# A change to a kernel

A Trainium2 kernel in Tile. Each change is traced through the code before it is run; then its result is given, and at the end why.

## The inputs

The reference program's inputs, by name, type and shape:

~~~text
x: float32 [32, 64, 256]
cond_1024: float32 [32, 256]
L0_cond_W: float32 [256, 512]
L0_cond_b: float32 [256]
L0_cond_alpha: float32 [256]
L0_ffn_W_A: float32 [8, 64, 256]
L0_ffn_W_B: float32 [8, 512, 64]
L0_ffn_W_up: float32 [8, 512, 256]
L0_ffn_W_down: float32 [8, 256, 512]
L1_cond_Wx: float32 [256, 256]
L1_cond_Wh: float32 [256, 256]
L1_cond_b: float32 [256]
L1_ffn_w1: float32 [1024, 256]
L1_ffn_w2: float32 [256, 1024]
~~~

## The kernel

This version passes the check below.

~~~python
from contextlib import ExitStack
import concourse.bass as bass
import concourse.tile as tile
from concourse import mybir
from concourse._compat import with_exitstack
from concourse.masks import make_identity
F32 = mybir.dt.float32
BF = mybir.dt.bfloat16
I32 = mybir.dt.int32
U32 = mybir.dt.uint32
AF = mybir.ActivationFunctionType
ALU = mybir.AluOpType
AX = mybir.AxisListType
PSUM = bass.MemoryType.PSUM
DRAM = bass.MemoryType.DRAM
SP = mybir.EngineType.SP
P = 128
B, T, D = 32, 64, 256
KC = D // P
TB = 256
NB = B * T // TB
NS = TB // B
TT = TB // P
E, R, F = 8, 64, 512
FC = F // P
REG = B * T
NT = (2 * B * T - E) // P + E
ROWS = E * REG + E * P
FC_R = 512
WBC = F // 2
WAC = KC * P
HID = 1024
HC = HID // P
EPS = 1e-5
MAGIC = 1.5 * 2.0**23
@with_exitstack
def two_layer_kernel(
    ctx: ExitStack,
    tc: tile.TileContext,
    x_tok: bass.AP,
    x_t: bass.AP,
    cond_t: bass.AP,
    w_c: bass.AP,
    b_c: bass.AP,
    alpha: bass.AP,
    w_a: bass.AP,
    w_b: bass.AP,
    w_up: bass.AP,
    w_dn: bass.AP,
    w_x: bass.AP,
    w_h: bass.AP,
    b_h: bass.AP,
    w1: bass.AP,
    w2: bass.AP,
    out: bass.AP,
):
    nc = tc.nc
    const = ctx.enter_context(tc.tile_pool(name="const", bufs=1))
    keep = ctx.enter_context(tc.tile_pool(name="keep", bufs=1))
    blk = ctx.enter_context(tc.tile_pool(name="blk", bufs=3))
    work = ctx.enter_context(tc.tile_pool(name="work", bufs=3))
    small = ctx.enter_context(tc.tile_pool(name="small", bufs=4))
    wts_p = ctx.enter_context(tc.tile_pool(name="wts_p", bufs=3))
    dram = ctx.enter_context(tc.tile_pool(name="dram", bufs=1, space=DRAM))
    ps_s = ctx.enter_context(tc.tile_pool(name="ps_s", bufs=1, space=PSUM))
    ps_g = ctx.enter_context(tc.tile_pool(name="ps_g", bufs=1, space=PSUM))
    ps_u = ctx.enter_context(tc.tile_pool(name="ps_u", bufs=1, space=PSUM))
    ps_m = ctx.enter_context(tc.tile_pool(name="ps_m", bufs=4, space=PSUM))
    def load(ap, tag, eng=None):
        t = const.tile(list(ap.shape), F32, tag=tag, name=tag)
        (eng or nc.sync).dma_start(out=t, in_=ap)
        return t
    xT, xtok = {}, {}
    def load_xT(k):
        xT[k] = blk.tile([P, KC, TB], F32, tag="xT", name=f"xT{k}")
        nc.sync.dma_start(out=xT[k], in_=x_t[:, k])
    wc = load(w_c, "wc")
    load_xT(0)
    condT = load(cond_t, "condT", nc.gpsimd)
    bc = load(b_c, "bc", nc.gpsimd)
    al = load(alpha, "al", nc.gpsimd)
    load_xT(1)
    wa = load(w_a, "wa")
    wx = load(w_x, "wx")
    wh = load(w_h, "wh")
    bh = load(b_h, "bh")
    w1f = load(w1, "w1f")
    w2f = load(w2, "w2f")
    ident = const.tile([P, P], F32, tag="ident", name="ident")
    make_identity(nc, ident)
    ident_b = const.tile([P, P], BF, tag="identb", name="ident_b")
    nc.vector.tensor_copy(ident_b, ident)
    ones = const.tile([P, TB], F32, tag="ones", name="ones")
    nc.gpsimd.memset(ones, 1.0)
    ones_b = const.tile([P, P], BF, tag="onesb", name="ones_b")
    nc.gpsimd.memset(ones_b, 1.0)
    before_f = const.tile([P, P], F32, tag="before_f", name="before_f")
    nc.gpsimd.affine_select(
        out=before_f, in_=ones[:, 0:P], pattern=[[1, P]], compare_op=ALU.is_gt,
        fill=0.0, base=0, channel_multiplier=-1,
    )
    before = const.tile([P, P], BF, tag="before", name="before")
    nc.vector.tensor_copy(before, before_f)
    half = const.tile([P, 2], F32, tag="half", name="half")
    nc.gpsimd.memset(half, 0.5)
    eid = const.tile([P, E], F32, tag="eid", name="eid")
    ebase = const.tile([P, E], F32, tag="ebase", name="ebase")
    for e in range(E):
        nc.gpsimd.memset(eid[:, e : e + 1], float(e))
        nc.gpsimd.memset(ebase[:, e : e + 1], float(e * REG))
    tno = const.tile([1, NT], F32, tag="tno", name="tno")
    for i in range(NT):
        nc.gpsimd.memset(tno[:, i : i + 1], float(i))
    leak1 = const.tile([P, KC], F32, tag="leak1", name="leak1")
    nc.vector.tensor_scalar(leak1, al, -1.0, 1.0, ALU.mult, ALU.add)
    leak = const.tile([P, KC, B], F32, tag="leak", name="leak")
    nc.vector.tensor_copy(leak, leak1.unsqueeze(2).to_broadcast([P, KC, B]))
    xg_rows = dram.tile([ROWS, D], F32, tag="xg_rows", name="xg_rows")
    yg_rows = dram.tile([NT * P, D], F32, tag="yg_rows", name="yg_rows")
    zero = const.tile([P, FC_R // P * D], F32, tag="zero", name="zero")
    nc.vector.memset(zero, 0.0)
    parts = xg_rows[0 : E * REG, :].rearrange("(e c p r) d -> c p e (r d)", e=E, p=P, r=FC_R // P)
    clears = [
        nc.scalar.dma_start(
            out=parts[c], in_=zero.unsqueeze(1).to_broadcast([P, E, FC_R // P * D])
        )
        for c in range(REG // FC_R)
    ]
    for r0 in range(E * REG, ROWS, FC_R):
        nc.scalar.dma_start(
            out=xg_rows[r0 : r0 + FC_R, :].rearrange("(p r) d -> p (r d)", p=P), in_=zero
        )
    w_ab = dram.tile([E, P, WBC + WAC], F32, tag="w_ab", name="w_ab")
    for par in range(2):
        for h in range(2):
            nc.scalar.dma_start(
                out=w_ab[par::2, h * R : (h + 1) * R, 0:WBC].rearrange("q r f -> r q f"),
                in_=w_b[par * R : (par + 1) * R, :, h * WBC : (h + 1) * WBC],
            )
    for kc in range(KC):
        for h in range(2):
            c0 = WBC + kc * P + h * R
            nc.scalar.dma_start(
                out=w_ab[:, :, c0 : c0 + R].rearrange("e p r -> p e r"),
                in_=wa[:, kc, :].rearrange("p (e r) -> p e r", e=E),
            )
    hs, hs2 = {}, {}
    def prefill(pst, w, w0, bias, src):
        for c in range(KC):
            cols = slice(c * P, (c + 1) * P)
            nc.tensor.matmul(
                pst[:, c, :], bias[0:1, cols], ones[0:1, :],
                start=(c == 0), stop=False, skip_group_check=True,
            )
            for kc in range(KC):
                nc.tensor.matmul(
                    pst[:, c, :], w[:, w0 + kc, cols], src[:, kc, :],
                    start=False, stop=(kc == KC - 1), skip_group_check=True,
                )
    def recur(pst, w, hp, t):
        s = slice(t * B, (t + 1) * B)
        for c in range(KC):
            for kc in range(KC):
                nc.tensor.matmul(
                    pst[:, c, s], w[:, kc, c * P : (c + 1) * P], hp[:, kc, :],
                    start=False, stop=(kc == KC - 1), skip_group_check=True,
                )
    def scan1(k):
        pst = ps_s.tile([P, KC, TB], F32, tag="s1", name=f"s1_{k}")
        prefill(pst, wc, KC, bc, xT[k])
        hs[k] = blk.tile([P, KC, TB], F32, tag="hs", name=f"hs{k}")
        for t in range(NS):
            s = slice(t * B, (t + 1) * B)
            if t:
                hp = hs[k][:, :, (t - 1) * B : t * B]
            else:
                hp = hs[k - 1][:, :, TB - B : TB] if k else condT
            v = small.tile([P, KC, B], F32, tag="v", name="v")
            nc.gpsimd.tensor_tensor(v, hp, leak, ALU.mult)
            recur(pst, wc, hp, t)
            g = small.tile([P, KC, B], F32, tag="g", name="g")
            nc.scalar.activation(g, pst[:, :, s], AF.Sigmoid)
            gz = small.tile([P, KC, B], F32, tag="gz", name="gz")
            nc.vector.tensor_tensor(gz, g, xT[k][:, :, s], ALU.mult)
            pre = small.tile([P, KC, B], F32, tag="pre", name="pre")
            nc.vector.tensor_tensor(pre, gz, v, ALU.add)
            nc.scalar.activation(hs[k][:, :, s], pre, AF.Tanh)
            yield
    taken = keep.tile([P, E], BF, tag="taken", name="taken")
    nc.gpsimd.memset(taken, 0.0)
    sels = keep.tile([P, NB * TT, 2, E], F32, tag="sels", name="sels")
    slot_f = keep.tile([P, NB * TT, 2], F32, tag="slot_f", name="slot_f")
    wts = {}
    scatters = []
    def route(k):
        for tt in range(TT):
            n = k * TT + tt
            cols = slice(tt * P, (tt + 1) * P)
            pg = ps_m.tile([P, E * R], F32, tag="m", name="pg")
            for kc in range(KC):
                nc.tensor.matmul(
                    pg, hs[k][:, kc, cols], wa[:, kc, :],
                    start=(kc == 0), stop=(kc == KC - 1),
                )
            sq = work.tile([P, E, R], F32, tag="sq", name="sq", bufs=2)
            nc.scalar.activation(sq, pg.rearrange("p (e r) -> p e r", e=E), AF.Square)
            sc = small.tile([P, E], F32, tag="sc", name="sc")
            nc.vector.tensor_reduce(sc, sq, AX.X, ALU.add)
            yield
            pt = ps_m.tile([P, D], F32, tag="m", name="pth")
            for c in range(KC):
                nc.tensor.transpose(pt[:, c * P : (c + 1) * P], hs[k][:, c, cols], ident)
            htok = work.tile([P, D], F32, tag="htok", name="htok")
            nc.scalar.activation(htok, pt, AF.Copy)
            top = small.tile([P, E], F32, tag="top", name="top")
            nc.vector.max(top, sc)
            best = small.tile([P, E], U32, tag="best", name="best")
            nc.vector.max_index(best, top, sc)
            bestf = small.tile([P, 2], F32, tag="bestf", name="bestf")
            nc.vector.tensor_copy(bestf, best[:, 0:2])
            sel = sels[:, n]
            for i in range(2):
                nc.vector.tensor_scalar(sel[:, i, :], eid, bestf[:, i : i + 1], None, ALU.is_equal)
            both = small.tile([P, E], BF, tag="both", name="both")
            nc.vector.tensor_tensor(both, sel[:, 0, :], sel[:, 1, :], ALU.add)
            pr = ps_m.tile([P, E], F32, tag="m", name="prk")
            nc.tensor.matmul(pr, before, both, start=True, stop=False)
            nc.tensor.matmul(pr, ones_b, taken, start=False, stop=True)
            nc.vector.tensor_tensor(taken, taken, both, ALU.add)
            yield
            row = small.tile([P, E], F32, tag="row", name="row")
            nc.vector.tensor_tensor(row, pr, ebase, ALU.add)
            mine = small.tile([P, 2, E], F32, tag="mine", name="mine")
            for i in range(2):
                nc.vector.tensor_tensor(mine[:, i, :], sel[:, i, :], row, ALU.mult)
            nc.vector.tensor_reduce(slot_f[:, n], mine, AX.X, ALU.add)
            slot = small.tile([P, 2], I32, tag="slot", name="slot")
            nc.vector.tensor_copy(slot, slot_f[:, n])
            for i in range(2):
                s = nc.gpsimd.indirect_dma_start(
                    out=xg_rows[:, :],
                    out_offset=bass.IndirectOffsetOnAxis(ap=slot[:, i : i + 1], axis=0),
                    in_=htok[:, :], in_offset=None,
                    bounds_check=E * REG - 1, oob_is_err=True,
                )
                for other in scatters:
                    tc.declare_no_dep(s.ins, other.ins, reason="rows of their own")
                for c, other in enumerate(clears):
                    if c * FC_R >= (k + 1) * TB:
                        tc.declare_no_dep(s.ins, other.ins, reason="rows out of reach so far")
                scatters.append(s)
            root = small.tile([P, 2], F32, tag="root", name="root")
            nc.gpsimd.tensor_tensor(root, top[:, 0:2], half, ALU.pow)
            dif = small.tile([P, 2], F32, tag="dif", name="dif")
            nc.vector.tensor_tensor(dif[:, 0:1], root[:, 0:1], root[:, 1:2], ALU.subtract)
            nc.vector.tensor_tensor(dif[:, 1:2], root[:, 1:2], root[:, 0:1], ALU.subtract)
            wts[n] = keep.tile([P, 2], F32, tag=f"wts{n}", name=f"wts{n}")
            nc.scalar.activation(wts[n], dif, AF.Sigmoid)
            yield
    table = keep.tile([1, 2, NT], I32, tag="table", name="table")
    yrow = keep.tile([P, NB * TT, 2], I32, tag="yrow", name="yrow")
    def make_table():
        pc = ps_m.tile([P, E], F32, tag="m", name="pc")
        nc.tensor.matmul(pc, ones_b, taken, start=True, stop=True)
        te = small.tile([P, E], F32, tag="te", name="te")
        nc.vector.tensor_scalar(te, pc, 1.0 / P, 0.5 - 0.5 / P, ALU.mult, ALU.add)
        nc.vector.tensor_scalar(te, te, MAGIC, -MAGIC, ALU.add, ALU.add)
        cum = small.tile([P, E], F32, tag="cum", name="cum")
        nc.vector.tensor_tensor_scan(cum, ones[:, 0:E], te, 0.0, ALU.mult, ALU.add)
        step = small.tile([1, E], F32, tag="step", name="step")
        nc.vector.tensor_scalar(step, te[0:1, :], -float(P), float(REG), ALU.mult, ALU.add)
        past = small.tile([1, NT, E], F32, tag="past", name="past")
        nc.vector.tensor_tensor(
            past, cum[0:1, :].unsqueeze(1).to_broadcast([1, NT, E]),
            tno.unsqueeze(2).to_broadcast([1, NT, E]), ALU.is_le,
        )
        tab = small.tile([1, 2, NT], F32, tag="tab", name="tab")
        nc.vector.tensor_reduce(tab[:, 0, :], past, AX.X, ALU.add)
        nc.vector.tensor_tensor(past, past, step.unsqueeze(1).to_broadcast([1, NT, E]), ALU.mult)
        nc.vector.tensor_reduce(tab[:, 1, :], past, AX.X, ALU.add)
        nc.vector.scalar_tensor_tensor(
            tab[:, 1, :], tno, float(P), tab[:, 1, :], ALU.mult, ALU.add
        )
        nc.vector.tensor_scalar(tab[:, 0, :], tab[:, 0, :], float(E - 1), None, ALU.min)
        nc.vector.tensor_copy(table, tab)
        gap = small.tile([P, E], F32, tag="gap", name="gap")
        nc.vector.tensor_tensor(gap, cum, te, ALU.subtract)
        nc.vector.scalar_tensor_tensor(gap, gap, float(P), ebase, ALU.mult, ALU.subtract)
        shift = small.tile([P, NB * TT * 2, E], F32, tag="shift", name="shift", bufs=1)
        nc.vector.tensor_tensor(
            shift, sels.rearrange("p n i e -> p (n i) e"),
            gap.unsqueeze(1).to_broadcast([P, NB * TT * 2, E]), ALU.mult,
        )
        moved = small.tile([P, NB * TT * 2], F32, tag="moved", name="moved", bufs=1)
        nc.vector.tensor_reduce(moved, shift, AX.X, ALU.add)
        nc.vector.tensor_tensor(
            yrow.rearrange("p n i -> p (n i)"), moved,
            slot_f.rearrange("p n i -> p (n i)"), ALU.add,
        )
    wab, wue, wde, xg, xgT, ghT, aT, ys = {}, {}, {}, {}, {}, {}, {}, {}
    def t_load(i):
        e_i = nc.values_load(
            table[0:1, 0, i : i + 1], [SP], min_val=0, max_val=E - 1,
            skip_runtime_bounds_check_because="held to E - 1 when the table is made",
        )
        r_i = nc.values_load(
            table[0:1, 1, i : i + 1], [SP], min_val=0, max_val=ROWS - P,
            skip_runtime_bounds_check_because="tiles start in a region or in the spare one",
        )
        xg[i] = work.tile([P, D], F32, tag="xg", name=f"xg{i}")
        nc.sync.dma_start(out=xg[i], in_=xg_rows[bass.ds(r_i, P), :])
        wab[i] = wts_p.tile([P, WBC + WAC], F32, tag="wab", name=f"wab{i}")
        nc.sync.dma_start(out=wab[i], in_=w_ab[bass.ds(e_i, 1)].rearrange("o p c -> (o p) c"))
        wue[i] = wts_p.tile([P, KC, F], F32, tag="wue", name=f"wue{i}")
        nc.sync.dma_start(out=wue[i], in_=w_up[:, bass.ds(e_i, 1)].rearrange("p o k f -> p (o k) f"))
        wde[i] = wts_p.tile([P, FC, D], F32, tag="wde", name=f"wde{i}")
        nc.sync.dma_start(out=wde[i], in_=w_dn[:, bass.ds(e_i, 1)].rearrange("p o c d -> p (o c) d"))
    def t_turn(i):
        pt = ps_m.tile([P, KC, P], F32, tag="m", name="ptx")
        for c in range(KC):
            nc.tensor.transpose(pt[:, c, :], xg[i][:, c * P : (c + 1) * P], ident)
        xgT[i] = work.tile([P, KC, P], F32, tag="xgT", name=f"xgT{i}")
        nc.vector.tensor_copy(xgT[i], pt)
    def t_gh(i):
        pt = ps_m.tile([P, P], F32, tag="m", name="pgh")
        for kc in range(KC):
            nc.tensor.matmul(
                pt, wab[i][:, WBC + kc * P : WBC + (kc + 1) * P], xgT[i][:, kc, :],
                start=(kc == 0), stop=(kc == KC - 1),
            )
        ghT[i] = work.tile([P, P], F32, tag="ghT", name=f"ghT{i}")
        nc.vector.tensor_copy(ghT[i], pt)
    sls = {}
    def t_g(i):
        g = ps_g.tile([P, 2, F], F32, tag="g", name="g")
        for j in range(FC // 2):
            for h in range(2):
                rows = slice(h * R, (h + 1) * R)
                nc.tensor.matmul(
                    g[:, h, j * P : (j + 1) * P],
                    wab[i][rows, j * P : (j + 1) * P], ghT[i][rows, :],
                    start=True, stop=True,
                )
        gv = g[:, :, 0 : 2 * P]
        sg = work.tile([P, 2, 2 * P], F32, tag="sg", name="sg")
        nc.scalar.activation(sg, gv, AF.Sigmoid)
        sls[i] = work.tile([P, 2, 2 * P], F32, tag="sl", name="sl")
        nc.vector.tensor_tensor(sls[i], sg, gv, ALU.mult)
    def t_up(i):
        u = ps_u.tile([P, FC, P], F32, tag="u", name="u")
        for f in range(FC):
            for kc in range(KC):
                nc.tensor.matmul(
                    u[:, f, :], wue[i][:, kc, f * P : (f + 1) * P], xgT[i][:, kc, :],
                    start=(kc == 0), stop=(kc == KC - 1),
                )
            if f == 1:
                yield
        aT[i] = work.tile([P, FC, P], F32, tag="a", name=f"a{i}")
        nc.vector.tensor_tensor(
            aT[i], sls[i].rearrange("p h (j c) -> p (h j) c", c=P), u, ALU.mult
        )
    def t_down(i):
        y = ps_m.tile([P, D], F32, tag="m", name="y")
        for f in range(FC):
            nc.tensor.matmul(
                y, aT[i][:, f, :], wde[i][:, f, :],
                start=(f == 0), stop=(f == FC - 1),
            )
            if f == 1:
                yield
        ys[i] = work.tile([P, D], F32, tag="ys", name=f"ys{i}")
        nc.scalar.activation(ys[i], y, AF.Copy)
        nc.sync.dma_start(out=yg_rows[i * P : (i + 1) * P, :], in_=ys[i])
    def tiles(ns):
        ns = list(ns)
        for j in range(-2, len(ns) + 1):
            at = lambda d: ns[j + d] if 0 <= j + d < len(ns) else None
            if j == -2:
                t_load(ns[0])
                if len(ns) > 1:
                    t_load(ns[1])
            if at(0) is not None:
                t_g(at(0))
                yield
                yield from t_up(at(0))
                yield
            if at(1) is not None:
                t_gh(at(1))
            if at(2) is not None:
                if j + 2 > 1:
                    t_load(at(2))
                t_turn(at(2))
            yield
            if at(-1) is not None:
                yield from t_down(at(-1))
                yield
    acc = {}
    def combine(k):
        acc[k] = blk.tile([P, TT, D], F32, tag="acc", name=f"acc{k}")
        xk = blk.tile([P, TT, D], F32, tag="xtok", name=f"xtok{k}")
        nc.sync.dma_start(out=xk, in_=x_tok[:, k])
        for tt in range(TT):
            n = k * TT + tt
            for i in range(2):
                yi = work.tile([P, D], F32, tag=f"y{i}", name="yi")
                nc.gpsimd.indirect_dma_start(
                    out=yi[:, :], out_offset=None, in_=yg_rows[:, :],
                    in_offset=bass.IndirectOffsetOnAxis(ap=yrow[:, n, i : i + 1], axis=0),
                    bounds_check=NT * P - 1, oob_is_err=True,
                )
                nc.vector.scalar_tensor_tensor(
                    acc[k][:, tt, :], yi, wts[n][:, i : i + 1],
                    acc[k][:, tt, :] if i else xk[:, tt, :], ALU.mult, ALU.add,
                )
            yield
    def scan2(k):
        xn = work.tile([P, KC, TB], F32, tag="xn", name="xn", bufs=2)
        pt = ps_m.tile([P, KC, TB], F32, tag="m", name="pt")
        for c in range(KC):
            for tt in range(TT):
                nc.tensor.transpose(
                    pt[:, c, tt * P : (tt + 1) * P], acc[k][:, tt, c * P : (c + 1) * P], ident
                )
        nc.scalar.activation(xn, pt, AF.Copy)
        pst = ps_s.tile([P, KC, TB], F32, tag="s1", name=f"s2_{k}")
        prefill(pst, wx, 0, bh, xn)
        hs2[k] = blk.tile([P, KC, TB], F32, tag="hs", name=f"hs2_{k}")
        yield
        for t in range(NS):
            s = slice(t * B, (t + 1) * B)
            if t:
                hp = hs2[k][:, :, (t - 1) * B : t * B]
            else:
                hp = hs2[k - 1][:, :, TB - B : TB] if k else condT
            recur(pst, wh, hp, t)
            nc.scalar.activation(hs2[k][:, :, s], pst[:, :, s], AF.Tanh)
            yield
    wq, ws_ = {}, {}
    def quant_w(name, src):
        n1, n2 = src.shape[1], src.shape[2]
        part = small.tile([P, 1], F32, tag="part", name="part")
        nc.vector.tensor_reduce(part, src, AX.XY, ALU.add, apply_absolute_value=True)
        pm = ps_m.tile([P, 1], F32, tag="m", name="pm")
        nc.tensor.matmul(pm, ones[:, 0:P], part, start=True, stop=True)
        s = const.tile([P, 1], F32, tag=f"s_{name}", name=f"s_{name}")
        nc.vector.tensor_scalar(s, pm, 1.0 / (P * n1 * n2), EPS, ALU.mult, ALU.max)
        inv = small.tile([P, 1], F32, tag="inv", name="inv")
        nc.vector.reciprocal(inv, s)
        q = const.tile([P, n1, n2], BF, tag=f"q_{name}", name=f"q_{name}")
        nc.vector.tensor_scalar(src, src, inv, 1.0, ALU.mult, ALU.min)
        nc.vector.tensor_scalar(src, src, -1.0, MAGIC, ALU.max, ALU.add)
        nc.vector.tensor_scalar(q, src, -MAGIC, None, ALU.add)
        wq[name], ws_[name] = q, s
    def quant_x(src, n, s_w, tag):
        am = small.tile([P, 1], F32, tag=f"am{tag}", name="am")
        nc.vector.tensor_reduce(am, src, AX.X, ALU.max, apply_absolute_value=True)
        nc.vector.tensor_scalar(am, am, EPS, None, ALU.max)
        sc = small.tile([P, 1], F32, tag=f"qs{tag}", name="qs")
        nc.vector.reciprocal(sc, am)
        nc.vector.tensor_scalar(sc, sc, 127.0, None, ALU.mult)
        dq = small.tile([P, 1], F32, tag=f"dq{tag}", name="dq")
        nc.vector.tensor_scalar(dq, am, 1.0 / 127.0, s_w, ALU.mult, ALU.mult)
        r = work.tile([P, n], F32, tag=f"r{tag}", name="r", bufs=2)
        nc.vector.tensor_scalar(r, src, sc, MAGIC, ALU.mult, ALU.add)
        q = work.tile([P, n], BF, tag=f"q{tag}", name="q", bufs=2)
        nc.vector.tensor_scalar(q, r, -MAGIC, 127.0, ALU.add, ALU.min)
        return q, dq
    def turn(q, n, tag):
        pt = ps_m.tile([P, n, P], BF, tag="m", name="ptb")
        for c in range(n):
            nc.tensor.transpose(pt[:, c, :], q[:, c * P : (c + 1) * P], ident_b)
        qT = work.tile([P, n, P], BF, tag=f"qT{tag}", name="qT", bufs=2)
        nc.vector.tensor_scalar(qT, pt, -128.0, None, ALU.max)
        return qT
    def ffn2(k):
        q1T, dq1, h1 = [], [], []
        for tt in range(TT):
            pt = ps_m.tile([P, D], F32, tag="m", name="ph")
            for c in range(KC):
                nc.tensor.transpose(
                    pt[:, c * P : (c + 1) * P], hs2[k][:, c, tt * P : (tt + 1) * P], ident
                )
            q, dq = quant_x(pt, D, ws_["w1"], "a")
            dq1.append(dq)
            yield
            q1T.append(turn(q, KC, "a"))
            yield
        for tt in range(TT):
            h = work.tile([P, HID], F32, tag="h1", name="h1", bufs=2)
            for o in range(HID // 512):
                cols = slice(o * 512, (o + 1) * 512)
                pm = ps_m.tile([P, 512], F32, tag="m", name="pm1")
                for kc in range(KC):
                    nc.tensor.matmul(
                        pm, q1T[tt][:, kc, :], wq["w1"][:, kc, cols],
                        start=(kc == 0), stop=(kc == KC - 1),
                    )
                nc.scalar.activation(h[:, cols], pm, AF.Gelu, scale=dq1[tt])
            h1.append(h)
        yield
        for tt in range(TT):
            q, dq2 = quant_x(h1[tt], HID, ws_["w2"], "b")
            yield
            q2T = turn(q, HC, "b")
            yield
            po = ps_m.tile([P, D], F32, tag="m", name="po")
            for c in range(HC):
                nc.tensor.matmul(
                    po, q2T[:, c, :], wq["w2"][:, c, :],
                    start=(c == 0), stop=(c == HC - 1),
                )
            o = work.tile([P, D], F32, tag="o", name="o")
            nc.vector.scalar_tensor_tensor(o, po, dq2, acc[k][:, tt, :], ALU.mult, ALU.add)
            r0 = k * TB + tt * P
            nc.sync.dma_start(out=out[r0 : r0 + P, :], in_=o)
            yield
    def run(*gens):
        for g in gens:
            for _ in g:
                pass
    def weave(a, b):
        for _ in a:
            next(b, None)
        run(b)
    behind = iter(())
    for k in range(NB):
        if k + 2 < NB:
            load_xT(k + 2)
        weave(scan1(k), behind)
        behind = route(k)
    run(behind)
    make_table()
    quant_w("w1", w1f)
    quant_w("w2", w2f)
    run(tiles(range(NT)))
    run(combine(0))
    for k in range(NB + 1):
        ahead = iter(())
        if k < NB:
            ahead = scan2(k)
        if k + 1 < NB:
            run(combine(k + 1))
        behind = ffn2(k - 1) if k else iter(())
        weave(ahead, behind)
def _layouts(i):
    def split(a, n):
        return a.reshape(n, P, *a.shape[1:]).swapaxes(0, 1)
    xs = i["x"].transpose(1, 0, 2).reshape(B * T, D)
    return {
        "x_tok": xs.reshape(NB, TT, P, D).transpose(2, 0, 1, 3),
        "x_t": xs.reshape(NB, TB, KC, P).transpose(3, 0, 2, 1),
        "cond_t": split(i["cond_1024"].T, KC),
        "w_c": split(i["L0_cond_W"].T, 2 * KC),
        "b_c": i["L0_cond_b"].reshape(1, D),
        "alpha": i["L0_cond_alpha"].reshape(KC, P).T,
        "w_a": split(i["L0_ffn_W_A"].reshape(E * R, D).T, KC),
        "w_b": i["L0_ffn_W_B"].reshape(E // 2, 2, F, R).transpose(1, 3, 0, 2).reshape(P, E // 2, F),
        "w_up": i["L0_ffn_W_up"].reshape(E, F, KC, P).transpose(3, 0, 2, 1),
        "w_dn": i["L0_ffn_W_down"].reshape(E, D, FC, P).transpose(3, 0, 2, 1),
        "w_x": split(i["L1_cond_Wx"], KC),
        "w_h": split(i["L1_cond_Wh"], KC),
        "b_h": i["L1_cond_b"].reshape(1, D),
        "w1": split(i["L1_ffn_w1"].T, KC),
        "w2": split(i["L1_ffn_w2"].T, HC),
    }
def kernel(**inputs):
    import numpy as _np
    import concourse.bacc as _bacc
    import concourse.tile as _tile
    from concourse.bass_utils import run_bass_kernel_spmd as _run
    nc = _bacc.Bacc("TRN2", target_bir_lowering=False, num_devices=1)
    arrays, args = {}, []
    for name, a in _layouts({k: _np.asarray(v) for k, v in inputs.items()}).items():
        a = _np.ascontiguousarray(a)
        arrays[f"in_{name}_dram"] = a
        args.append(nc.dram_tensor(f"in_{name}_dram", a.shape, F32, kind="ExternalInput").ap())
    args.append(nc.dram_tensor("out_dram", (B * T, D), F32, kind="ExternalOutput").ap())
    with _tile.TileContext(nc) as tc:
        two_layer_kernel(tc, *args)
    r = _run(nc, [arrays], core_ids=[0])
    got = r.results[0]["out_dram"]
    return _np.ascontiguousarray(got.reshape(T, B, D).transpose(1, 0, 2))
~~~

## The check

Each version is built for the chip and then run in the instruction-level simulator with its race detector on. The run must end, and the outputs must be finite and agree with the reference within bounds. A version can fail by a data race, a semaphore race, a deadlock, NaN or inf, wrong values, a read of memory that it has not written, or a refusal by the build. The simulator fills memory that was never written with NaN and refuses most reads of bytes that still belong to an earlier tile. Tile gives a tile its slot at its first write; tiles of one tag take their slots in the order in which the code first writes them, while other ready work may be reordered; a deadlock over slots is found when the kernel is built.

## Change 1, to the kernel above

~~~diff
--- before.py
+++ after.py
@@ -23,12 +23,19 @@
 TT = TB // P
 E, R, F = 8, 64, 512
 FC = F // P
-REG = B * T
+NTT = NB * TT
+REG = B * T + P
 NT = (2 * B * T - E) // P + E
-ROWS = E * REG + E * P
-FC_R = 512
+ROWS = E * REG + P
+RW = D + 2
+YROWS = 2 * B * T + P
+G = 4
+GW = P // G
 WBC = F // 2
 WAC = KC * P
+AHEAD = 3
+WB = AHEAD + 2
+XB = AHEAD + 4
 HID = 1024
 HC = HID // P
 EPS = 1e-5
@@ -60,7 +67,7 @@
     blk = ctx.enter_context(tc.tile_pool(name="blk", bufs=3))
     work = ctx.enter_context(tc.tile_pool(name="work", bufs=3))
     small = ctx.enter_context(tc.tile_pool(name="small", bufs=4))
-    wts_p = ctx.enter_context(tc.tile_pool(name="wts_p", bufs=3))
+    wts_p = ctx.enter_context(tc.tile_pool(name="wts_p", bufs=WB))
     dram = ctx.enter_context(tc.tile_pool(name="dram", bufs=1, space=DRAM))
     ps_s = ctx.enter_context(tc.tile_pool(name="ps_s", bufs=1, space=PSUM))
     ps_g = ctx.enter_context(tc.tile_pool(name="ps_g", bufs=1, space=PSUM))
@@ -84,8 +91,7 @@
     wx = load(w_x, "wx")
     wh = load(w_h, "wh")
     bh = load(b_h, "bh")
-    w1f = load(w1, "w1f")
-    w2f = load(w2, "w2f")
+    w1f = load(w1, "wf", nc.gpsimd)
     ident = const.tile([P, P], F32, tag="ident", name="ident")
     make_identity(nc, ident)
     ident_b = const.tile([P, P], BF, tag="identb", name="ident_b")
@@ -105,42 +111,39 @@
     nc.gpsimd.memset(half, 0.5)
     eid = const.tile([P, E], F32, tag="eid", name="eid")
     ebase = const.tile([P, E], F32, tag="ebase", name="ebase")
-    for e in range(E):
-        nc.gpsimd.memset(eid[:, e : e + 1], float(e))
-        nc.gpsimd.memset(ebase[:, e : e + 1], float(e * REG))
     tno = const.tile([1, NT], F32, tag="tno", name="tno")
-    for i in range(NT):
-        nc.gpsimd.memset(tno[:, i : i + 1], float(i))
+    zrow = keep.tile([P, RW], F32, tag="zrow", name="zrow")
+    ezero = const.tile([P, E], F32, tag="ezero", name="ezero")
+    def more_constants():
+        nc.gpsimd.iota(eid, [[1, E]], channel_multiplier=0, allow_small_or_imprecise_dtypes=True)
+        nc.gpsimd.iota(ebase, [[REG, E]], channel_multiplier=0, allow_small_or_imprecise_dtypes=True)
+        nc.gpsimd.iota(tno, [[1, NT]], channel_multiplier=0, allow_small_or_imprecise_dtypes=True)
+        nc.gpsimd.memset(zrow, 0.0)
+        nc.gpsimd.iota(
+            zrow[:, D : D + 1].bitcast(I32), [[0, 1]], base=2 * B * T, channel_multiplier=1
+        )
+        nc.gpsimd.iota(
+            ezero, [[REG, E]], channel_multiplier=1, allow_small_or_imprecise_dtypes=True
+        )
     leak1 = const.tile([P, KC], F32, tag="leak1", name="leak1")
     nc.vector.tensor_scalar(leak1, al, -1.0, 1.0, ALU.mult, ALU.add)
     leak = const.tile([P, KC, B], F32, tag="leak", name="leak")
     nc.vector.tensor_copy(leak, leak1.unsqueeze(2).to_broadcast([P, KC, B]))
-    xg_rows = dram.tile([ROWS, D], F32, tag="xg_rows", name="xg_rows")
-    yg_rows = dram.tile([NT * P, D], F32, tag="yg_rows", name="yg_rows")
-    zero = const.tile([P, FC_R // P * D], F32, tag="zero", name="zero")
-    nc.vector.memset(zero, 0.0)
-    parts = xg_rows[0 : E * REG, :].rearrange("(e c p r) d -> c p e (r d)", e=E, p=P, r=FC_R // P)
-    clears = [
-        nc.scalar.dma_start(
-            out=parts[c], in_=zero.unsqueeze(1).to_broadcast([P, E, FC_R // P * D])
-        )
-        for c in range(REG // FC_R)
-    ]
-    for r0 in range(E * REG, ROWS, FC_R):
-        nc.scalar.dma_start(
-            out=xg_rows[r0 : r0 + FC_R, :].rearrange("(p r) d -> p (r d)", p=P), in_=zero
-        )
+    more_constants()
+    xg_rows = dram.tile([ROWS, RW], F32, tag="xg_rows", name="xg_rows")
+    yd_rows = dram.tile([YROWS, D], F32, tag="yd_rows", name="yd_rows")
+    spare = nc.sync.dma_start(out=xg_rows[E * REG : ROWS, :], in_=zrow)
     w_ab = dram.tile([E, P, WBC + WAC], F32, tag="w_ab", name="w_ab")
     for par in range(2):
         for h in range(2):
-            nc.scalar.dma_start(
+            nc.sync.dma_start(
                 out=w_ab[par::2, h * R : (h + 1) * R, 0:WBC].rearrange("q r f -> r q f"),
                 in_=w_b[par * R : (par + 1) * R, :, h * WBC : (h + 1) * WBC],
             )
     for kc in range(KC):
         for h in range(2):
             c0 = WBC + kc * P + h * R
-            nc.scalar.dma_start(
+            nc.sync.dma_start(
                 out=w_ab[:, :, c0 : c0 + R].rearrange("e p r -> p e r"),
                 in_=wa[:, kc, :].rearrange("p (e r) -> p e r", e=E),
             )
@@ -161,10 +164,12 @@
         s = slice(t * B, (t + 1) * B)
         for c in range(KC):
             for kc in range(KC):
-                nc.tensor.matmul(
-                    pst[:, c, s], w[:, kc, c * P : (c + 1) * P], hp[:, kc, :],
-                    start=False, stop=(kc == KC - 1), skip_group_check=True,
-                )
+                for j in range(G):
+                    f = c * P + j * GW
+                    nc.tensor.matmul(
+                        pst[j * GW : (j + 1) * GW, c, s], w[:, kc, f : f + GW], hp[:, kc, :],
+                        start=False, stop=(kc == KC - 1), skip_group_check=True,
+                    )
     def scan1(k):
         pst = ps_s.tile([P, KC, TB], F32, tag="s1", name=f"s1_{k}")
         prefill(pst, wc, KC, bc, xT[k])
@@ -188,9 +193,6 @@
             yield
     taken = keep.tile([P, E], BF, tag="taken", name="taken")
     nc.gpsimd.memset(taken, 0.0)
-    sels = keep.tile([P, NB * TT, 2, E], F32, tag="sels", name="sels")
-    slot_f = keep.tile([P, NB * TT, 2], F32, tag="slot_f", name="slot_f")
-    wts = {}
     scatters = []
     def route(k):
         for tt in range(TT):
@@ -210,15 +212,20 @@
             pt = ps_m.tile([P, D], F32, tag="m", name="pth")
             for c in range(KC):
                 nc.tensor.transpose(pt[:, c * P : (c + 1) * P], hs[k][:, c, cols], ident)
-            htok = work.tile([P, D], F32, tag="htok", name="htok")
-            nc.scalar.activation(htok, pt, AF.Copy)
+            htok = work.tile([P, 2, RW], F32, tag="htok", name="htok")
+            nc.gpsimd.iota(
+                htok[:, :, D].bitcast(I32), [[B * T, 2]], base=n * P, channel_multiplier=1
+            )
+            nc.scalar.activation(
+                htok[:, :, 0:D], pt.unsqueeze(1).to_broadcast([P, 2, D]), AF.Copy
+            )
             top = small.tile([P, E], F32, tag="top", name="top")
             nc.vector.max(top, sc)
             best = small.tile([P, E], U32, tag="best", name="best")
             nc.vector.max_index(best, top, sc)
             bestf = small.tile([P, 2], F32, tag="bestf", name="bestf")
             nc.vector.tensor_copy(bestf, best[:, 0:2])
-            sel = sels[:, n]
+            sel = small.tile([P, 2, E], F32, tag="sel", name="sel")
             for i in range(2):
                 nc.vector.tensor_scalar(sel[:, i, :], eid, bestf[:, i : i + 1], None, ALU.is_equal)
             both = small.tile([P, E], BF, tag="both", name="both")
@@ -233,35 +240,35 @@
             mine = small.tile([P, 2, E], F32, tag="mine", name="mine")
             for i in range(2):
                 nc.vector.tensor_tensor(mine[:, i, :], sel[:, i, :], row, ALU.mult)
-            nc.vector.tensor_reduce(slot_f[:, n], mine, AX.X, ALU.add)
             slot = small.tile([P, 2], I32, tag="slot", name="slot")
-            nc.vector.tensor_copy(slot, slot_f[:, n])
-            for i in range(2):
-                s = nc.gpsimd.indirect_dma_start(
-                    out=xg_rows[:, :],
-                    out_offset=bass.IndirectOffsetOnAxis(ap=slot[:, i : i + 1], axis=0),
-                    in_=htok[:, :], in_offset=None,
-                    bounds_check=E * REG - 1, oob_is_err=True,
-                )
-                for other in scatters:
-                    tc.declare_no_dep(s.ins, other.ins, reason="rows of their own")
-                for c, other in enumerate(clears):
-                    if c * FC_R >= (k + 1) * TB:
-                        tc.declare_no_dep(s.ins, other.ins, reason="rows out of reach so far")
-                scatters.append(s)
+            slot_f = small.tile([P, 2], F32, tag="slot_f", name="slot_f")
+            nc.vector.tensor_reduce(slot_f, mine, AX.X, ALU.add)
+            nc.vector.tensor_copy(slot, slot_f)
             root = small.tile([P, 2], F32, tag="root", name="root")
             nc.gpsimd.tensor_tensor(root, top[:, 0:2], half, ALU.pow)
             dif = small.tile([P, 2], F32, tag="dif", name="dif")
             nc.vector.tensor_tensor(dif[:, 0:1], root[:, 0:1], root[:, 1:2], ALU.subtract)
             nc.vector.tensor_tensor(dif[:, 1:2], root[:, 1:2], root[:, 0:1], ALU.subtract)
-            wts[n] = keep.tile([P, 2], F32, tag=f"wts{n}", name=f"wts{n}")
-            nc.scalar.activation(wts[n], dif, AF.Sigmoid)
-            yield
+            nc.scalar.activation(htok[:, :, D + 1], dif, AF.Sigmoid)
+            yield
+            for i in range(2):
+                scatter(htok[:, i, :], slot[:, i : i + 1])
+            yield
+    def scatter(rows, slot):
+        s = nc.gpsimd.indirect_dma_start(
+            out=xg_rows[:, :],
+            out_offset=bass.IndirectOffsetOnAxis(ap=slot, axis=0),
+            in_=rows, in_offset=None, bounds_check=E * REG - 1, oob_is_err=True,
+        )
+        for other in scatters + [spare]:
+            tc.declare_no_dep(s.ins, other.ins, reason="rows of their own")
+        scatters.append(s)
     table = keep.tile([1, 2, NT], I32, tag="table", name="table")
-    yrow = keep.tile([P, NB * TT, 2], I32, tag="yrow", name="yrow")
     def make_table():
         pc = ps_m.tile([P, E], F32, tag="m", name="pc")
         nc.tensor.matmul(pc, ones_b, taken, start=True, stop=True)
+        zslot = small.tile([P, E], I32, tag="zslot", name="zslot")
+        nc.vector.tensor_tensor(zslot, pc, ezero, ALU.add)
         te = small.tile([P, E], F32, tag="te", name="te")
         nc.vector.tensor_scalar(te, pc, 1.0 / P, 0.5 - 0.5 / P, ALU.mult, ALU.add)
         nc.vector.tensor_scalar(te, te, MAGIC, -MAGIC, ALU.add, ALU.add)
@@ -282,21 +289,10 @@
             tab[:, 1, :], tno, float(P), tab[:, 1, :], ALU.mult, ALU.add
         )
         nc.vector.tensor_scalar(tab[:, 0, :], tab[:, 0, :], float(E - 1), None, ALU.min)
+        nc.vector.tensor_scalar(tab[:, 1, :], tab[:, 1, :], float(E * REG), None, ALU.min)
         nc.vector.tensor_copy(table, tab)
-        gap = small.tile([P, E], F32, tag="gap", name="gap")
-        nc.vector.tensor_tensor(gap, cum, te, ALU.subtract)
-        nc.vector.scalar_tensor_tensor(gap, gap, float(P), ebase, ALU.mult, ALU.subtract)
-        shift = small.tile([P, NB * TT * 2, E], F32, tag="shift", name="shift", bufs=1)
-        nc.vector.tensor_tensor(
-            shift, sels.rearrange("p n i e -> p (n i) e"),
-            gap.unsqueeze(1).to_broadcast([P, NB * TT * 2, E]), ALU.mult,
-        )
-        moved = small.tile([P, NB * TT * 2], F32, tag="moved", name="moved", bufs=1)
-        nc.vector.tensor_reduce(moved, shift, AX.X, ALU.add)
-        nc.vector.tensor_tensor(
-            yrow.rearrange("p n i -> p (n i)"), moved,
-            slot_f.rearrange("p n i -> p (n i)"), ALU.add,
-        )
+        for e in range(E):
+            scatter(zrow, zslot[:, e : e + 1])
     wab, wue, wde, xg, xgT, ghT, aT, ys = {}, {}, {}, {}, {}, {}, {}, {}
     def t_load(i):
         e_i = nc.values_load(
@@ -307,7 +303,7 @@
             table[0:1, 1, i : i + 1], [SP], min_val=0, max_val=ROWS - P,
             skip_runtime_bounds_check_because="tiles start in a region or in the spare one",
         )
-        xg[i] = work.tile([P, D], F32, tag="xg", name=f"xg{i}")
+        xg[i] = wts_p.tile([P, RW], F32, tag="xg", name=f"xg{i}", bufs=XB)
         nc.sync.dma_start(out=xg[i], in_=xg_rows[bass.ds(r_i, P), :])
         wab[i] = wts_p.tile([P, WBC + WAC], F32, tag="wab", name=f"wab{i}")
         nc.sync.dma_start(out=wab[i], in_=w_ab[bass.ds(e_i, 1)].rearrange("o p c -> (o p) c"))
@@ -330,7 +326,7 @@
             )
         ghT[i] = work.tile([P, P], F32, tag="ghT", name=f"ghT{i}")
         nc.vector.tensor_copy(ghT[i], pt)
-    sls = {}
+    sls, stores = {}, []
     def t_g(i):
         g = ps_g.tile([P, 2, F], F32, tag="g", name="g")
         for j in range(FC // 2):
@@ -370,50 +366,49 @@
             if f == 1:
                 yield
         ys[i] = work.tile([P, D], F32, tag="ys", name=f"ys{i}")
-        nc.scalar.activation(ys[i], y, AF.Copy)
-        nc.sync.dma_start(out=yg_rows[i * P : (i + 1) * P, :], in_=ys[i])
+        nc.scalar.activation(ys[i], y, AF.Identity, scale=xg[i][:, D + 1 : D + 2])
+        s = nc.gpsimd.indirect_dma_start(
+            out=yd_rows[:, :],
+            out_offset=bass.IndirectOffsetOnAxis(ap=xg[i][:, D : D + 1].bitcast(I32), axis=0),
+            in_=ys[i][:, :], in_offset=None, bounds_check=YROWS - 1, oob_is_err=True,
+        )
+        for other in stores:
+            tc.declare_no_dep(s.ins, other.ins, reason="rows of their own, or read by nobody")
+        stores.append(s)
     def tiles(ns):
         ns = list(ns)
+        at = lambda j: ns[j] if 0 <= j < len(ns) else None
         for j in range(-2, len(ns) + 1):
-            at = lambda d: ns[j + d] if 0 <= j + d < len(ns) else None
-            if j == -2:
-                t_load(ns[0])
-                if len(ns) > 1:
-                    t_load(ns[1])
-            if at(0) is not None:
-                t_g(at(0))
+            for d in range(AHEAD if j == -2 else 0):
+                t_load(at(d))
+            if at(j) is not None:
+                t_g(at(j))
                 yield
-                yield from t_up(at(0))
+                yield from t_up(at(j))
                 yield
-            if at(1) is not None:
-                t_gh(at(1))
-            if at(2) is not None:
-                if j + 2 > 1:
-                    t_load(at(2))
-                t_turn(at(2))
-            yield
-            if at(-1) is not None:
-                yield from t_down(at(-1))
+            if at(j + 1) is not None:
+                t_gh(at(j + 1))
+            if at(j + 2) is not None:
+                t_turn(at(j + 2))
+            if j >= 0 and at(j + AHEAD) is not None:
+                t_load(at(j + AHEAD))
+            yield
+            if at(j - 1) is not None:
+                yield from t_down(at(j - 1))
                 yield
     acc = {}
     def combine(k):
         acc[k] = blk.tile([P, TT, D], F32, tag="acc", name=f"acc{k}")
-        xk = blk.tile([P, TT, D], F32, tag="xtok", name=f"xtok{k}")
-        nc.sync.dma_start(out=xk, in_=x_tok[:, k])
-        for tt in range(TT):
-            n = k * TT + tt
-            for i in range(2):
-                yi = work.tile([P, D], F32, tag=f"y{i}", name="yi")
-                nc.gpsimd.indirect_dma_start(
-                    out=yi[:, :], out_offset=None, in_=yg_rows[:, :],
-                    in_offset=bass.IndirectOffsetOnAxis(ap=yrow[:, n, i : i + 1], axis=0),
-                    bounds_check=NT * P - 1, oob_is_err=True,
-                )
-                nc.vector.scalar_tensor_tensor(
-                    acc[k][:, tt, :], yi, wts[n][:, i : i + 1],
-                    acc[k][:, tt, :] if i else xk[:, tt, :], ALU.mult, ALU.add,
-                )
-            yield
+        nc.sync.dma_start(out=acc[k], in_=x_tok[:, k])
+        yk = blk.tile([P, 2, TT, D], F32, tag="yk", name=f"yk{k}", bufs=2)
+        for i in range(2):
+            r0 = i * B * T + k * TB
+            nc.sync.dma_start(
+                out=yk[:, i], in_=yd_rows[r0 : r0 + TB, :].rearrange("(t p) d -> p t d", p=P)
+            )
+        nc.vector.tensor_tensor(acc[k], acc[k], yk[:, 0], ALU.add)
+        nc.vector.tensor_tensor(acc[k], acc[k], yk[:, 1], ALU.add)
+        yield
     def scan2(k):
         xn = work.tile([P, KC, TB], F32, tag="xn", name="xn", bufs=2)
         pt = ps_m.tile([P, KC, TB], F32, tag="m", name="pt")
@@ -438,6 +433,8 @@
             yield
     wq, ws_ = {}, {}
     def quant_w(name, src):
+        if src is None:
+            src = load(w2.rearrange("p (k a) d -> p k (a d)", k=KC), "wf", nc.gpsimd)
         n1, n2 = src.shape[1], src.shape[2]
         part = small.tile([P, 1], F32, tag="part", name="part")
         nc.vector.tensor_reduce(part, src, AX.XY, ALU.add, apply_absolute_value=True)
@@ -448,10 +445,15 @@
         inv = small.tile([P, 1], F32, tag="inv", name="inv")
         nc.vector.reciprocal(inv, s)
         q = const.tile([P, n1, n2], BF, tag=f"q_{name}", name=f"q_{name}")
+        wq[name] = q if name == "w1" else q.rearrange("p k (a d) -> p (k a) d", d=D)
+        ws_[name] = s
+        yield
         nc.vector.tensor_scalar(src, src, inv, 1.0, ALU.mult, ALU.min)
+        yield
         nc.vector.tensor_scalar(src, src, -1.0, MAGIC, ALU.max, ALU.add)
+        yield
         nc.vector.tensor_scalar(q, src, -MAGIC, None, ALU.add)
-        wq[name], ws_[name] = q, s
+        yield
     def quant_x(src, n, s_w, tag):
         am = small.tile([P, 1], F32, tag=f"am{tag}", name="am")
         nc.vector.tensor_reduce(am, src, AX.X, ALU.max, apply_absolute_value=True)
@@ -461,7 +463,7 @@
         nc.vector.tensor_scalar(sc, sc, 127.0, None, ALU.mult)
         dq = small.tile([P, 1], F32, tag=f"dq{tag}", name="dq")
         nc.vector.tensor_scalar(dq, am, 1.0 / 127.0, s_w, ALU.mult, ALU.mult)
-        r = work.tile([P, n], F32, tag=f"r{tag}", name="r", bufs=2)
+        r = src if n == HID else work.tile([P, n], F32, tag=f"r{tag}", name="r", bufs=2)
         nc.vector.tensor_scalar(r, src, sc, MAGIC, ALU.mult, ALU.add)
         q = work.tile([P, n], BF, tag=f"q{tag}", name="q", bufs=2)
         nc.vector.tensor_scalar(q, r, -MAGIC, 127.0, ALU.add, ALU.min)
@@ -531,9 +533,12 @@
         behind = route(k)
     run(behind)
     make_table()
-    quant_w("w1", w1f)
-    quant_w("w2", w2f)
-    run(tiles(range(NT)))
+    def slowly(*gens):
+        for g in gens:
+            for _ in g:
+                for _ in range(8):
+                    yield
+    weave(tiles(range(NT)), slowly(quant_w("w1", w1f), quant_w("w2", None)))
     run(combine(0))
     for k in range(NB + 1):
         ahead = iter(())
~~~

### Trace

1. Hunks, in order.
- Constants: `REG` 2176, `NT` 39, `ROWS` 17536, `RW` 258, `YROWS` 4224, `GW` 32, `AHEAD` 3, `WB` 5, `XB` 7.
- `wts_p` bufs 3 → 5; `w1f` takes tag `wf`; `w2f` is gone.
- `eid`, `ebase`, `tno`, `ezero` come from iota; `zrow` is new; the clears become one `spare` DMA; `w_ab` DMAs move to SP.
- `recur`: four column tiles of 32 partitions.
- `route`: `htok` [P,2,258] carries row number and weight; scatters move to the end.
- `make_table`: `zslot`, eight `zrow` scatters, clamp at `E * REG`.
- `t_load`: `xg` with 7 bufs; `t_down` scales and scatters into `yd_rows`.
- `tiles`: new load schedule.
- `combine`: plain DMAs from `yd_rows`.
- `quant_w` becomes a generator; `quant_x` rounds in place for `HID`; the driver weaves both.

2. Does every tile get a `t_load`? The prologue `for d in range(AHEAD if j == -2 else 0)` loads tiles 0, 1, 2 at j = -2. The steady line is `if j >= 0 and at(j + AHEAD) is not None: t_load(at(j + AHEAD))`.
- j = -2: loads 0–2, `t_turn(0)`.
- j = -1: `t_gh(0)`, `t_turn(1)`, no load.
- j = 0: `t_g(0)`, `t_up(0)`, `t_gh(1)`, `t_turn(2)`, load 3.
- j = 1: `t_turn(3)`, load 4, `t_down(0)`.
- j = 35: load 38; j = 36: `t_turn(38)`; j = 39: `t_down(38)`.
Tile m ≥ 3 is loaded at j = m−3 and first read at j = m−2. No dictionary key is missing.

3. Slots of `wts_p`. `wde[i]` is last read in `t_down(i)` at j = i+1, after the load of i+4 in that trip: tiles i..i+4 are live, 5 slots, `WB` = 5. The load of i+5 at j = i+2 follows. `xg[i]` lives to the same `t_down(i)` and its scatter, with 7 slots. `wab` and `wue` are released at j = i. No slot cycle forms. Tag `wf` has one slot: the `w2` load is traced after the last line of `quant_w("w1")`, which is the last reader of `w1f`. `w2` [P,8,256] viewed with k = 2, a = 4 is [P,2,1024], and `"p k (a d) -> p (k a) d"` restores index c = 4k + a. The tiles generator yields about 6 times per tile, over 200 times; `slowly` needs 2·4·8 = 64. `pm` is written and read within one segment, so it holds an `m` slot briefly.

4. SBUF per partition, in bytes.
- `const`: wc 4096, condT 256, bc 1024, wa 4096, wx 2048, wh 2048, bh 1024, wf 8192, ident 512, identb 256, ones 1024, onesb 256, before_f 512, before 256, leak 256, tno 160, q_w1 4096, q_w2 4096, small tiles about 250: about 34.5 K.
- `keep`: about 1.4 K.
- `blk`: xT, hs, acc 3·6144, yk 2·4096: 26624.
- `work`: sq 4096, htok 3·2064 = 6192, xgT 3072, ghT 1536, sg 6144, sl 6144, a 6144, ys 3072, xn 4096, ra 2048, qa 1024, qb 4096, qTa 1024, qTb 4096, h1 8192, o 3072: 64048.
- `small`: four tags of 256·4 = 4096, past 1248·4 = 4992, tab 312·4 = 1248, about 20 small tags × 128 to 256: about 13.5 K.
- `wts_p`: (2048 + 4096 + 4096)·5 = 51200, xg 7·1032 = 7224: about 58.5 K.
The total is about 198,600 bytes = 194 KiB. The Trainium skill, SBUF — State Buffer, gives about 208 KiB usable, so some 14 KiB remain.

5. `recur` in column tiles. `pst` is [P,2,256] fp32, one bank. `prefill` has `start=(c == 0)` on a 128-partition matmul, clearing all four quadrants, and its later matmuls write every column. The new matmuls use `start=False`, output partitions 0, 32, 64, 96 and weight columns `f : f + GW`, so each adds on set bits. The Trainium skill, PSUM — Partial Sum Buffer, allows different column tiles in one bank on disjoint partitions; all four use the full 128 rows, so no row tiles meet.

6. Are unwritten rows of `xg_rows` read now the clears are gone? Expert e with count c has rows e·REG..e·REG+c−1 scattered by `route`. `zslot = pc + ezero` = c + e·REG + p, so `zrow` fills the next 128 rows; c ≤ 2048 keeps c+127 ≤ 2175 < `REG`. Its tiles read ceil(c/128)·128 ≤ c+127 rows. For c = 513: te = round(4.008 + 0.496) = 5, rows 0..639 read, 0..640 written. Tiles past the last have `past` all ones: row = 128·i + 8·REG − 128·Σte ≥ `E * REG`, clamped to 17408 = `ROWS - P`, which `spare` writes. Columns 256 and 257 of `htok` are written by the iota and the sigmoid before `scatter`; `zrow` is memset whole, then column 256 overwritten. `declare_no_dep` links only scatters and `spare`, whose rows are disjoint; the `xg` loads keep their dependence on all writers of `xg_rows`.

7. `taken` is bf16 holding per-partition counts up to 16, exact; `pc` sums in fp32; 17407 is exact for the I32 `zslot`.

8. Rows of `yd_rows`. A real row carries i·2048 + n·128 + p, each written once, covering 0..4095, which `combine` reads at `r0 = i * B * T + k * TB` with `(t p)` matching `x_tok`. The weight in column 257 for pick i is sigmoid(dif[i]), as before. Within one scatter, are the indices unique? Padding rows carry 4096 + p′, with p′ distinct inside a tile because a tile reads one expert's padding only. Unique.

9. Across scatters the padding indices repeat. For expert e with c mod 128 = r > 0, the last tile writes rows 4096..4096+(127−r); row 4096 is written by every partial tile. Σte lies between 32 and 39, and every one of the 39 − Σte spare tiles writes all of 4096..4223. If all experts were exact multiples there would be 7 spare tiles, so two or more writers of row 4096 exist for any routing. The line `tc.declare_no_dep(s.ins, other.ins, reason="rows of their own, or read by nobody")` removes the write-after-write edge between every pair of stores.

10. Is there another order between those stores? Store i reads `ys[i]` (3 bufs) and `xg[i]` (7 bufs). `ys[i+3]` waits on store i, so stores three or more apart are ordered through the activation; stores i, i+1, i+2 are not. All are issued on GpSimd, but the Trainium skill, DMA: Bandwidth & Descriptors, states that two DMAs on the same queue are not ordered without a completion wait. The tail decides: the last partial tile and the spare tiles are adjacent. With eight partial experts, Σte is 32 plus the padding over 128, typically 35–37, leaving two to four spare tiles, 36, 37, 38 for Σte = 36, each writing rows 4096..4223 with no wait between neighbours. The values are zero and `combine` never reads them, so outputs are unaffected, yet these are unordered writes to the same DRAM bytes. Whether the detector honours the declaration is not shown in the printed lines.

11. Remaining places. `scale=xg[i][:, D + 1 : D + 2]` is an fp32 [P,1] SBUF pointer, legal on ScalarE. In-place `r = src` reads and writes the same addresses of `h1`, after `am` has read it, and the old values of `h1` have no later reader. `zslot` has one PSUM input.

12. Weighing. Slots, space, PSUM flags and unwritten reads all close. What stands is steps 9–10: neighbouring stores into `yd_rows` rows 4096..4223 with their ordering declared away and no slot wait between them. The forecast is a data race at the tail of the expert tiles; a pass remains possible if the declaration exempts the pair.

Verdict before the run: it fails with a data race (chance of passing: 38 in 100).

### Result

The version failed with a data race.

~~~text
RaceCondition: Single-core race (core 0)
WRITE(yd_rows_142) without proper synchronization with prior op WRITE(yd_rows_142) that updates DMASW7_49 to 160, but this WRITE only waited on DMASW7_49 >= 144. Both are SDMA packets (numbered per (queue, engine) ring, over the whole run, in the order their producers registered them): prior is packet #79 on SWDGE queue 0 (qPoolDynamic) engine 15; current is packet #80 on SWDGE queue 0 (qPoolDynamic) engine 0: different SDMA engines of one queue, and nothing but a waited semaphore orders packets across engines. Remedy: wait the earlier DMA's semaphore before issuing the later one, or keep ever [cut]
Prior Instruction I-4677 :  PL DMACopy wait:S[Activation_49]>=247 out=[dt.float32@yd_rows_142_set:[[256, 4224], [1, 256]]] in=[dt.float32@ys34_4673_set:[[256, 128], [1, 256]], dt.int32@xg34_4444_set+256:[[258, 128], [1, 1]], R[Pool_val_4223_4675]] queue=qPoolDynamic mode=Copy oob_is_err=True cce_op=AluOpType.bypass single_packet=False ant_dge_precooked=False  update:S[DMASW7_49]+=16
Current Instruction I-4717 :  PL DMACopy wait:S[Activation_49]>=249 out=[dt.float32@yd_rows_142_set:[[256, 4224], [1, 256]]] in=[dt.float32@ys35_4713_set:[[256, 128], [1, 256]], dt.int32@xg35_4498_set+256:[[258, 128], [1, 1]], R[Pool_val_4223_4715]] queue=qPoolDynamic mode=Copy oob_is_err=True cce_op=AluOpType.bypass single_packet=False ant_dge_precooked=False  update:S[DMASW0_49]+=16
~~~

## Trying a fix

Steps 9 and 10 found this fault. I-4677 and I-4717 are the stores of `ys34` and `ys35`; both touch padding rows from 4096. The second needs `DMASW7_49` at 160 but waited only for 144, because the loop over `stores` removed their edge.

~~~diff
--- before.py
+++ after.py
@@ -327,5 +327,5 @@
         ghT[i] = work.tile([P, P], F32, tag="ghT", name=f"ghT{i}")
         nc.vector.tensor_copy(ghT[i], pt)
-    sls, stores = {}, []
+    sls = {}
     def t_g(i):
         g = ps_g.tile([P, 2, F], F32, tag="g", name="g")
@@ -368,12 +368,9 @@
         ys[i] = work.tile([P, D], F32, tag="ys", name=f"ys{i}")
         nc.scalar.activation(ys[i], y, AF.Identity, scale=xg[i][:, D + 1 : D + 2])
-        s = nc.gpsimd.indirect_dma_start(
+        nc.gpsimd.indirect_dma_start(
             out=yd_rows[:, :],
             out_offset=bass.IndirectOffsetOnAxis(ap=xg[i][:, D : D + 1].bitcast(I32), axis=0),
             in_=ys[i][:, :], in_offset=None, bounds_check=YROWS - 1, oob_is_err=True,
         )
-        for other in stores:
-            tc.declare_no_dep(s.ins, other.ins, reason="rows of their own, or read by nobody")
-        stores.append(s)
     def tiles(ns):
         ns = list(ns)
~~~

Without the declaration, each store into `yd_rows` keeps its write-after-write edge and waits for the earlier store to land, so repeated padding rows are ordered. The added edges run forward in program order and should close no slot cycle; no tile grows. The `xg_rows` declarations stay, since those scatters and `spare` use disjoint rows. The remaining risk is a second fault in `combine`, `scan2` or `ffn2`, which come after the reported stores. Chance of passing: 89 in 100.

The patched version passed the check.

The run confirms that with the declarations between stores gone the race is cured and the outputs agree; the patched version was not run on a chip. It does not confirm which rows met, since the message names none. The patch adds more order than needed: stores of full tiles, whose rows are their own, now wait too, so their overlap is given up. In `scatter` the declarations cover disjoint rows; nothing needs mending there.

## Why change 1 failed

The rule is that a shared queue does not order the writes of two DMAs; a waited semaphore does. It comes from the Trainium skill, DMA: Bandwidth & Descriptors. A declaration that two stores are independent is sound only where their rows are disjoint or where another wait already orders them. Before the change each store had rows of its own, `yg_rows[i * P : (i + 1) * P, :]`.

By the code only the checker objects: both writes carry zeros to the rows they share and `combine` reads rows 0..4095 (not run on a chip).

The trace in hindsight. Steps 9 and 10 decided it, and both hold on the point that counts. Step 10's "typically 35–37" and its example of Σte = 36 were guesses at the routing; the reported pair, tiles 34 and 35, likely fits Σte = 35. The doubt in steps 10 and 12, whether the declaration exempts the pair, is settled: the detector reported the race regardless. Step 4's `small` and `keep` totals were estimates. The patched version showed no second fault.

To carry over. When indirect-DMA stores are freed from each other with `declare_no_dep`, work out the index values for padding and spare tiles too, and check that no two stores without a semaphore wait between them share a row. Being read by nobody does not satisfy the race detector.
